# A change to a kernel

A Trainium2 kernel in raw Bass. Each change is traced through the code before it is run; then its result is given, and at the end why.

## The inputs

The reference program's inputs, by name, type and shape:

~~~text
x: float32 [4, 256, 512]
ctx_4096: float32 [4, 64, 512]
g_xattn: float32 [2]
g_ffn: float32 [2]
L0_xattn_Wq: float32 [512, 4096]
L0_xattn_bq: float32 [4096]
L0_xattn_Wkv: float32 [512, 2048]
L0_xattn_bkv: float32 [2048]
L0_xattn_Wo: float32 [4096, 512]
L0_xattn_bo: float32 [512]
L0_ffn_w_gate_up: float32 [2752, 512]
L0_ffn_w_down: float32 [512, 1376]
L1_xattn_Wq: float32 [512, 4096]
L1_xattn_Wk: float32 [512, 1024]
L1_xattn_Wv: float32 [512, 1024]
L1_xattn_Wo: float32 [4096, 512]
L1_xattn_q_norm_w: float32 [128]
L1_xattn_k_norm_w: float32 [128]
L1_ffn_base_W: float32 [512, 512]
L1_ffn_gate_W: float32 [28, 512]
L1_ffn_lora_A: float32 [28, 8, 512]
L1_ffn_lora_B: float32 [28, 512, 8]
~~~

## The kernel

This version passes the check below. Parts that the changes do not touch are left out, as marked.

~~~python
import math
import concourse.bass as bass
from concourse import mybir
from contextlib import ExitStack
F32 = mybir.dt.float32
F32R = mybir.dt.float32r
ALU = mybir.AluOpType
ACT = mybir.ActivationFunctionType
AX = mybir.AxisListType
PART = 128
BATCH, SEQ, HID = 4, 256, 512
CTX = 64
CH = HID // PART
NT = BATCH * SEQ // PART
HD = 128
NKV = 8
GH = 4
# ... lines 18 to 20 left out
NEXP, RANK = 28, 8
LR = NEXP * RANK
LN_EPS, RMS_EPS = 1e-5, 1e-6
# ... lines 24 to 27 left out
def f(ap):
    return ap.bitcast(F32)
def mm3(pe, out, w, m, start, stop):
    pe.matmul(out, w[1], m[0], start=start, stop=False)
    pe.matmul(out, w[0], m[1], start=False, stop=False)
    return pe.matmul(out, w[0], m[0], start=False, stop=stop)
# ... lines 34 to 44 left out
class LayerNorm:
# ... lines 46 to 54 left out
    def pool_rstd(self, pool, c, t):
# ... lines 56 to 58 left out
        pool.tensor_scalar(k.ln_nb[:, t:t + 1], k.ln_mv[:, t, 0:1], -1.0, None, ALU.mult).then_inc(self.ms, 1)
        pool.wait_ge(self.ms, 2 * m + 1)
        pool.tensor_tensor(k.ln_rs[:, t:t + 1], k.ln_rs[:, t:t + 1], k.minus_half[:, 0:1], ALU.pow).then_inc(self.ms, 1)
        pool.wait_ge(self.ms, 2 * m + 2)
        pool.tensor_tensor(k.ln_nb[:, t:t + 1], k.ln_nb[:, t:t + 1], k.ln_rs[:, t:t + 1], ALU.mult).then_inc(self.rstd, 1)
    def act_norm(self, act, c, t):
        k, m = self.k, NT * c + t
        act.wait_ge(self.rstd, m + 1)
        if m >= 2:
            act.wait_ge(self.turned, m - 1)
        n = HID - 1 if c == 0 else HID
        act.activation(k.xn_tok[:, t % 2, 0:n], k.x[:, t, 0:n], ACT.Identity, bias=k.ln_nb[:, t:t + 1],
                       scale=k.ln_rs[:, t:t + 1]).then_inc(self.xn, 1)
# ... lines 72 to 79 left out
    def act_hi(self, act, c, t, bank):
        k, m = self.k, NT * c + t
        act.wait_ge(self.turned, m + 1)
        act.activation(k.xnT[0][:, :, t * PART:(t + 1) * PART], bank.rearrange("p (c q) -> p c q", c=CH),
                       ACT.Copy).then_inc(self.hi_done, 1)
    def dve_lo(self, dve, c, t, bank):
        k, m = self.k, NT * c + t
        dve.wait_ge(self.hi_done, m + 1)
        dve.tensor_tensor(k.xnT[1][:, :, t * PART:(t + 1) * PART], bank.rearrange("p (c q) -> p c q", c=CH),
                          f(k.xnT[0][:, :, t * PART:(t + 1) * PART]), ALU.subtract).then_inc(self.split, 1)
def attn0_phase(nc, k, sem, ln):
    in_ctx, in_x, in_small = sem("in_ctx"), [sem(f"in_x{t}") for t in range(4)], sem("in_small")
    ident0, ident, gates, gbo_done, ctx_hi, ctx_lo, xn_one, bo_added = (
        sem(n) for n in ("ident0", "ident", "gates", "gbo", "ctx_hi", "ctx_lo", "xn_one", "bo_added"))
    kv_in, q_in, o_in, kv_hi, q_hi, o_hi, kv_lo, q_lo, o_lo, bias_in = (
        sem("a0_" + n) for n in ("kv_in", "q_in", "o_in", "kv_hi", "q_hi", "o_hi", "kv_lo", "q_lo", "o_lo", "bias_in"))
# ... lines 96 to 103 left out
    ORDER = sum(OWN_PREP.values(), []) + sum(NEXT_PREP.values(), [])
    FILLS, OWN = len(ORDER), sum(map(len, OWN_PREP.values()))
    HEAD = FILLS - OWN
    LN_TILES = 4
    HEAD_ORDER = [("kv", 0), ("kv", 1)] + [("wk", j) for j in range(8)] + [("vw", 0, 0)]
# ... lines 109 to 119 left out
    def place(base, fill):
        if base is None:
            at = slot = HEAD_ORDER.index(fill)
        else:
            at, slot = base + ORDER.index(fill), HEAD + ORDER.index(fill)
# ... lines 125 to 144 left out
    def sync(sp):
# ... lines 146 to 163 left out
        sp.wait_ge(q_lo, NKV * CONV["q"])
# ... lines 165 to 167 left out
    def gpsimd(pool):
# ... lines 169 to 171 left out
        def lo_piece(kind, g, i):
            s = piece(kind, i)
            pool.wait_ge(hi_of[kind], CONV[kind] * g + i + 1)
            pool.tensor_tensor(wts[kind][1][:, s], raw[kind][:, s], f(wts[kind][0][:, s]), ALU.subtract).then_inc(lo_of[kind], 1)
# ... lines 176 to 209 left out
        def body(g, nxt):
            for t in range(NT):
# ... lines 212 to 215 left out
                pool.tensor_tensor(p, p, spread(k.rinv0[:, t % 4, :]), ALU.mult).then_inc(p_ready, 1)
# ... lines 217 to 222 left out
                if isinstance(g, int) and g == 0:
                    pool.tensor_tensor(k.x[:, t, :], k.x[:, t, :], k.gbo[:, :], ALU.add).then_inc(bo_added, 1)
        pool.memset(k.ident[:, :], 0.0).then_inc(ident0, 1)
        pool.memset(k.minus_half[:, :], -0.5)
        pool.wait_ge(ident0, 1)
        pool.affine_select(out=k.ident[:, :], in_=k.ident[:, :], compare_op=ALU.not_equal, fill=1.0,
                           base=0, pattern=[[-1, PART]], channel_multiplier=1).then_inc(ident, 1)
        pool.wait_ge(ctx_hi, 1)
        pool.tensor_tensor(k.ctxT[1][:, :], k.xn_tok[:, :, :].rearrange("p a b -> p (a b)"), f(k.ctxT[0][:, :]),
                           ALU.subtract).then_inc(ctx_lo, 1)
# ... lines 233 to 244 left out
    def vector(dve):
        def head_kv():
# ... lines 247 to 250 left out
            dve.tensor_tensor(k.w_kv[1][:, :], k.raw_kv[:, 0:KVW], f(k.w_kv[0][:, :]), ALU.subtract).then_inc(kv_lo, CONV["kv"])
        def head_q():
# ... lines 253 to 261 left out
            dve.tensor_copy(k.w_q[0][:, :], k.raw_q[:, :]).then_inc(q_hi, CONV["q"])
            dve.wait_ge(q_hi, CONV["q"])
            dve.tensor_tensor(k.w_q[1][:, :], k.raw_q[:, :], f(k.w_q[0][:, :]), ALU.subtract).then_inc(q_lo, CONV["q"])
# ... lines 265 to 267 left out
        def prep(base, fill):
            (at, bank), kind = place(base, fill), fill[0]
            dve.wait_ge(prep_hi, at + 1)
# ... lines 271 to 288 left out
        def x_add(g, t):
# ... lines 290 to 292 left out
            dve.scalar_tensor_tensor(out=k.x[:, t, :], in0=o_bank[t % 2], scalar=k.gate[:, 0:1],
                                     in1=k.x[:, t, :], op0=ALU.mult, op1=ALU.add).then_inc(x_done, 1)
        def body(g, nxt):
            base = HEAD + FILLS * g
            for s in range(NT + 3):
# ... lines 298 to 316 left out
                if 2 <= s < NT + 2:
                    t = s - 2
                    dve.wait_ge(pt_hi, n - 1)
                    dve.tensor_tensor(k.pT0[1][:, t % 2, :], pt_bank[:, 0:256], f(k.pT0[0][:, t % 2, :]),
                                      ALU.subtract).then_inc(pt_lo, 1)
# ... lines 322 to 353 left out
    def scalar(act):
        def prep(base, fill):
            (at, bank), kind = place(base, fill), fill[0]
            act.wait_ge(prep_full, at + 1)
# ... lines 358 to 376 left out
        def body(g, nxt):
            base = HEAD + FILLS * g
            for s in range(NT + 3):
# ... lines 380 to 384 left out
                if 2 <= s < NT + 2:
                    act.wait_ge(pt_full, n - 1)
                    act.activation(k.pT0[0][:, s % 2, :], pt_bank[:, 0:256], ACT.Copy).then_inc(pt_hi, 1)
# ... lines 388 to 403 left out
        act.activation(k.gbo[:, :], k.bo[:, :], ACT.Copy, scale=k.gate[:, 0:1]).then_inc(gbo_done, 1)
# ... lines 405 to 420 left out
    def tensor(pe):
        def prep(base, fill, g):
            (at, bank), kind = place(base, fill), fill[0]
            if not (isinstance(at, int) and at < 3):
                pe.wait_ge(prep_free, at - 2)
# ... lines 426 to 432 left out
            elif kind == "wk":
                c, hp = divmod(fill[1], 2)
                if fill[1] == 0:
                    pe.wait_ge(prep_free, place(base, ("kv", 0))[0] + 1)
                    pe.wait_ge(q_lo, CONV["q"] * (g + 1))
# ... lines 438 to 497 left out
        pe.wait_ge(ident, 1)
# ... lines 499 to 514 left out
def ffn0_loads(k, sem):
# ... lines 516 to 543 left out
    def w_lo(eng, n):
        raw, hi, lo = chunk(n)
        eng.wait_ge(k.gu_whi, n + 1)
        eng.tensor_tensor(lo, raw, f(hi), ALU.subtract).then_inc(k.gu_wlo, 1)
    k.gu_whi = sem("f0_gu_whi")
    k.ffn0_gate_up, k.ffn0_down, k.ffn0_slices, k.ffn0_w_hi, k.ffn0_w_lo = gate_up, down, slices, w_hi, w_lo
def ffn0_phase(nc, k, sem, ln):
# ... lines 551 to 561 left out
    def ln_tiles(n):
        if 0 <= n < 3:
            return 1, 5 + n, o_bank[n]
        if IC + 1 <= n < IC + 5:
            return 2, n - IC - 1, o_bank[n - IC - 1]
        return None
    with nc.Block() as block:
# ... lines 569 to 581 left out
        def _(pool):
            def dn(i):
# ... lines 584 to 586 left out
                pool.tensor_tensor(k.w_dn[1][p, i, :], raw[p, (i - i0) * HID:(i - i0 + 1) * HID],
                                   f(k.w_dn[0][p, i, :]), ALU.subtract).then_inc(dn_lo, 1)
            for n, (half, i) in enumerate(STEPS):
# ... lines 590 to 597 left out
                pool.tensor_tensor(k.hT[1][p, i, :], k.f_h[p, n % 2, :], f(k.hT[0][p, i, :]), ALU.subtract).then_inc(h_lo, 1)
# ... lines 599 to 603 left out
        def _(dve):
# ... lines 605 to 613 left out
            for n, (half, i) in enumerate(STEPS):
# ... lines 615 to 621 left out
                dve.scalar_tensor_tensor(out=k.f_a[p, s, :], in0=k.f_tanh[p, s, :], scalar=1.0, in1=gate_bank[s][p, :],
                                         op0=ALU.add, op1=ALU.mult).then_inc(a_done, 1)
# ... lines 624 to 626 left out
                dve.scalar_tensor_tensor(out=k.f_h[p, s, :], in0=k.f_a[p, s, :], scalar=0.5, in1=up_bank[s][p, :],
                                         op0=ALU.mult, op1=ALU.mult).then_inc(h_done, 1)
# ... lines 629 to 632 left out
                if i == IC - 1:
                    for j in range(4):
                        dve.wait_ge(o_full, 4 * half + j + 1)
                        t = 4 * half + j
                        dve.scalar_tensor_tensor(out=k.x[:, t, :], in0=o_bank[j][:, :], scalar=k.gate[:, 2:3],
                                                 in1=k.x[:, t, :], op0=ALU.mult, op1=ALU.add).then_inc(x_done, 1)
# ... lines 639 to 646 left out
        def _(act):
            def hi(n):
# ... lines 649 to 651 left out
                act.activation(k.hT[0][p, i, :], k.f_h[p, n % 2, :], ACT.Copy).then_inc(h_hi, 1)
# ... lines 653 to 696 left out
def attn1_loads(k, sem):
# ... lines 698 to 701 left out
    def split_kv(dve):
        dve.wait_ge(k.a1_in["kv"], 16)
        dve.tensor_copy(k.w_kv[0][:, :], raw["kv"]).then_inc(k.a1_kv_whi, 2)
        dve.wait_ge(k.a1_kv_whi, 2)
        dve.tensor_tensor(k.w_kv[1][:, :], raw["kv"], f(k.w_kv[0][:, :]), ALU.subtract).then_inc(k.a1_kv_wlo, 2)
    k.a1_kv_whi, k.a1_kv_wlo = sem("a1_kv_whi"), sem("a1_kv_wlo")
# ... lines 708 to 721 stand in the diff
    def sems(*names):
        return [sem("a1_" + n) for n in names]
# ... lines 724 to 742 stand in the diff
            "q": [w[:, :, :].rearrange("p a b -> p (a b)") for w in k.w_q],
            "o": [w[:, :, :].rearrange("p a b -> p (a b)") for w in k.w_o]}
    cols = {"kv": CH * 2 * HD, "q": CH * GH * HD, "o": GH * HID}
    raw = {"kv": k.raw_kv, "q": k.raw_q, "o": k.raw_o}
    arrived = k.a1_in
    whi, wlo = {"kv": kv_whi, "q": q_whi, "o": o_whi}, {"kv": kv_wlo, "q": q_wlo, "o": o_wlo}
    def y_start(b):
        return (0, 8, 15, 23)[b]
    def y_bank(b, kind, j=0):
        order = ["kv"] + (["cx"] if b % 2 == 0 else []) + ["q0", "q1", "pv0", "pv1", "d0", "d1"]
# ... lines 753 to 766 stand in the diff
        return ap.rearrange("p (b k) -> p b k", b=2)
# ... lines 768 to 775 stand in the diff
    def weights(kind, g, i):
        s = piece(kind, i)
        if kind == "kv" and isinstance(g, int) and g == NKV:
            c = slice(2 * i, 2 * i + 2)
            return k.raw_ag[:, c, :], k.w_ag[0][:, c, 0:LR + NEXP], k.w_ag[1][:, c, 0:LR + NEXP]
# ... lines 781 to 787 left out
    ffn1 = Ffn1(k, sem, ln, free={"kv": kv_wlo, "q": q_wlo, "exp": exp_done, "scores": s_full, "w_kv": kv_full,
                                  "turned": t_split, "x": x_added, "whi": kv_whi}, conv=CONV, units=UNITS)
    with nc.Block() as block:
# ... lines 791 to 801 left out
        def _(pool):
            def p_scale(n, j):
# ... lines 804 to 806 left out
                pool.tensor_tensor(p, p, k.rinv[:, stat(j)].unsqueeze(2).to_broadcast([PART, 2, KEYS]),
                                   ALU.mult).then_inc(p_scaled_pool, 1)
            def body(g, first, nxt):
                for b in range(BATCH):
                    n = BATCH * g + b
                    pool.wait_ge(ssk_ready, n + 1)
                    pool.tensor_tensor(k.rk[:, :], k.ssk[:, :], k.rms_eps[:, 0:3], ALU.add).then_inc(rk_ms, 1)
                    pool.wait_ge(rk_ms, n + 1)
                    pool.tensor_tensor(k.rk[:, :], k.rk[:, :], k.minus_half[:, 0:3], ALU.pow).then_inc(rk_ready, 1)
# ... lines 816 to 826 stand in the diff
                for t in range(4, NT):
                    ln.pool_rstd(pool, 3, t)
            loop(pool, body, tail)
        @block.vector
        def _(dve):
            def w_lo(kind, g, i):
                src, hi, lo = weights(kind, g, i)
                dve.wait_ge(whi[kind], CONV[kind] * g + i + 1)
                dve.tensor_tensor(lo, src, f(hi), ALU.subtract).then_inc(wlo[kind], 1)
            def t_lo(n, b, j):
                hp, kt = divmod(j, 3)
                bank = x_bank(b, "t", j)
                dve.wait_ge(t_hi, 6 * (n - 1) + j + 1)
# ... lines 840 to 842 left out
                else:
                    for i in range(2):
                        last = dve.tensor_tensor(k.pT[0][halves[1 - i], 2, 2 * hp + i, :], bank[halves[i], 0:SEQ],
                                                 f(k.pT[0][halves[i], 2, 2 * hp + i, :]), ALU.subtract)
                last.then_inc(t_split, 1)
            def pv_lo(n, b, hp):
                dve.wait_ge(pv_hi, 2 * (n - 1) + hp + 1)
                dve.tensor_tensor(k.oT[1][:, 2 * hp:2 * hp + 2, :],
                                  y_bank(b, "pv", hp)[:, :].rearrange("p (h q) -> p h q", h=2),
                                  f(k.oT[0][:, 2 * hp:2 * hp + 2, :]), ALU.subtract).then_inc(pv_split, 1)
            def x_add(n, b, j):
                t = 2 * ((b - 1) % BATCH) + j
# ... lines 855 to 868 stand in the diff
                if j == 0:
                    dve.wait_ge(rq_ready, n + 1)
                dve.wait_ge(mx_ready, 4 * n + j + 1)
                dve.scalar_tensor_tensor(out=k.nb[:, stat(j)], in0=k.mx[:, stat(j)], scalar=-1.0, in1=k.rq[:, stat(j)],
                                         op0=ALU.mult, op1=ALU.mult).then_inc(nb_ready, 1)
            def scale_p(n, j):
                tile, hp = PAIRS[j]
                dve.wait_ge(exp_done, 4 * n + j + 1)
                dve.reciprocal(k.rinv[:, stat(j)], k.rs[:, stat(j)]).then_inc(rinv_ready, 1)
# ... lines 878 to 886 stand in the diff
                    n, prev = BATCH * g + b, not (first and b == 0)
                    dve.wait_ge(kv_hi, n + 1)
                    bank = y_bank(b, "kv")[:, :].rearrange("p (t n) -> p t n", t=2)
                    dve.tensor_tensor(k.v[1][:, b, 0:2, :], bank[:, :, HD:2 * HD], f(k.v[0][:, b, 0:2, :]),
                                      ALU.subtract).then_inc(kv_split, 1)
                    if b % 2 == 0:
                        dve.wait_ge(cx_hi, 2 * g + b // 2 + 1)
                        for i in range(2):
                            for half in (slice(0, 64), slice(64, PART)):
# ... lines 896 to 898 left out
                        last.then_inc(cx_split, 1)
# ... lines 900 to 905 left out
                    for i in range(nk):
                        last = dve.tensor_tensor_reduce(k.dump[:, 2 * GH + i, :], k.k_raw[:, i, :], k.k_raw[:, i, :], 1.0, 0.0,
                                                        ALU.mult, ALU.add, k.ssk[:, i:i + 1])
                    last.then_inc(ssk_ready, 1)
                    if not nxt and b >= 2:
                        ln.dve_stats(dve, 3, 2 * b - 4)
                        ln.dve_stats(dve, 3, 2 * b - 3)
                    if not prev:
                        ln.dve_stats(dve, 2, 6)
# ... lines 915 to 920 stand in the diff
                    last.then_inc(k_scaled, 1)
# ... lines 922 to 934 stand in the diff
                                                    in1=f(k.kT[0][:, b, CTX:KEYS]), op0=ALU.mult, op1=ALU.subtract)
                    if b % 2 == 0:
                        for at in (slice(0, CTX), slice(KEYS, KEYS + CTX)):
                            last = dve.scalar_tensor_tensor(
# ... lines 939 to 951 stand in the diff
                    if split_next:
                        w_lo("kv", g + 1, 0)
                    scale_p(n, 0)
                    if split_next:
                        w_lo("kv", g + 1, 1)
                    if prev:
                        x_add(n, b, 0)
                    for i, tile in enumerate(ln_tiles(n)):
# ... lines 960 to 978 left out
            def tail(n):
# ... lines 980 to 998 left out
                dve.wait_ge(x_added, 2 * n - 1)
# ... lines 1000 to 1004 left out
                dve.wait_ge(x_added, 2 * n)
# ... lines 1006 to 1022 left out
            dve.tensor_tensor(flat["q"][1][:, :], raw["q"][:, :], f(flat["q"][0][:, :]),
                              ALU.subtract).then_inc(wlo["q"], CONV["q"])
            dve.wait_ge(stats_set, 1)
            loop(dve, body, tail)
        @block.scalar
        def _(act):
            def t_evac(n, b, j):
                hp, kt = divmod(j, 3)
                bank = x_bank(b, "t", j)
                act.wait_ge(t_full, 6 * (n - 1) + j + 1)
                if kt < 2:
                    last = act.activation(k.pT[0][:, kt, 2 * hp:2 * hp + 2, :], bank.rearrange("p (h q) -> p h q", h=2), ACT.Copy)
                else:
                    for i in range(2):
                        last = act.activation(k.pT[0][halves[i], 2, 2 * hp + i, :], bank[halves[i], 0:SEQ], ACT.Copy)
                last.then_inc(t_hi, 1)
            def pv_evac(n, b, hp):
# ... lines 1040 to 1045 stand in the diff
                act.activation(hi, src, ACT.Copy).then_inc(whi[kind], 1)
            def body(g, first, nxt):
                for b in range(BATCH):
                    n, prev = BATCH * g + b, not (first and b == 0)
                    split_next = b == BATCH - 1
                    act.wait_ge(kv_full, n + 1)
                    bank = y_bank(b, "kv")[:, :].rearrange("p (t n) -> p t n", t=2)
                    act.activation(k.k_raw[:, 0:2, :], bank[:, :, 0:HD], ACT.Copy)
                    act.activation(k.v[0][:, b, 0:2, :], bank[:, :, HD:2 * HD], ACT.Copy).then_inc(kv_hi, 1)
                    if b % 2 == 0:
                        act.wait_ge(cx_full, 2 * g + b // 2 + 1)
                        act.activation(k.k_raw[:, 2, :], y_bank(b, "cx")[:, 0:HD], ACT.Copy)
                        for i in range(2):
                            for half in (slice(0, 64), slice(64, PART)):
                                last = act.activation(k.v[0][half, b + i, 2, :],
                                                      y_bank(b, "cx")[64 * i:64 * i + 64, HD:2 * HD], ACT.Copy)
                        last.then_inc(cx_hi, 1)
# ... lines 1063 to 1076 stand in the diff
                    if b % 2 == 0:
                        for at in (slice(0, CTX), slice(KEYS, KEYS + CTX)):
                            last = act.activation(k.kT[0][:, b:b + 2, at], two(bank[:, SEQ:SEQ + 2 * CTX]),
                                                  ACT.Copy, scale=k.qkw[:, 0:1])
# ... lines 1081 to 1096 stand in the diff
                        if split_next and j == 2:
                            w_hi("q", g + 1, 2)
                            w_hi("q", g + 1, 3)
                        if b == 0 and j == 3:
                            if not first:
                                act.wait_ge(d_full, 2 * n)
# ... lines 1103 to 1111 stand in the diff
                        if j == 1:
                            for i, tile in enumerate(ln_tiles(n)):
                                ln.act_hi(act, *tile, ln_bank(b, i))
            def tail(n):
                ffn1.act_ag(act, 0)
# ... lines 1117 to 1136 left out
                for s in range(3, NT):
# ... lines 1138 to 1142 left out
                    if s == 3:
                        ln.act_norm(act, 3, 7)
                ffn1.act_hgT(act, NT - 1)
            loop(act, body, tail)
        @block.tensor
        def _(pe):
            def turn(n, b, j, alone=False):
                hp, kt = divmod(j, 3)
# ... lines 1151 to 1162 stand in the diff
                    pe.wait_ge(t_split, 6 * (n - 1) + j - 1)
                bank = x_bank(b, "t", j)
                if kt == 2:
                    for tile in range(2):
                        last = pe.transpose(bank[:, tile * PART:(tile + 1) * PART],
                                            p_pair(tile, hp)[:, SEQ:SEQ + 2 * CTX], k.ident[:, :])
                else:
                    for hh in range(2):
                        for tile in range(2):
                            last = pe.transpose(bank[:, (2 * hh + tile) * PART:(2 * hh + tile + 1) * PART],
                                                k.p1[:, tile, 2 * hp + hh, CTX * hh + kt * PART:CTX * hh + (kt + 1) * PART],
                                                k.ident[:, :])
                last.then_inc(t_full, 1)
            def p_v(n, b, hp, alone=False):
# ... lines 1177 to 1183 stand in the diff
                for w in (k.v[1], k.v[0]):
                    last = pe.matmul(y_bank(b, "pv", hp)[:, :], w[:, pb, 2, :], k.pT[0][:, 2, 2 * hp:2 * hp + 2, :],
                                     start=False, stop=w is k.v[0])
                last.then_inc(pv_full, 1)
            def out(n, b, j):
                pe.wait_ge(pv_split, 2 * n)
                for h in range(GH):
                    last = mm3(pe, y_bank(b, "d", j)[:, :], [w[:, h, j * PART:(j + 1) * PART] for w in k.oT],
                               [w[:, h, :] for w in k.w_o], h == 0, h == GH - 1)
                last.then_inc(d_full, 1)
            def scores(n, b, j):
# ... lines 1195 to 1206 stand in the diff
                for b in range(BATCH):
                    n, prev = BATCH * g + b, not (first and b == 0)
                    deep = not (first and b < 2)
                    if b == 0:
                        pe.wait_ge(kv_wlo, CONV["kv"] * (g + 1))
                    if deep:
                        pe.wait_ge(x_added, 2 * (n - 2) + 1)
                    for tile in range(2):
                        t = 2 * b + tile
                        for c in range(CH):
                            last = mm3(pe, y_bank(b, "kv")[:, tile * 256:tile * 256 + 256],
                                       [w[:, c, t * PART:(t + 1) * PART] for w in k.xnT],
                                       [w[:, c, :] for w in w_kv3], c == 0, c == CH - 1)
                    last.then_inc(kv_full, 1)
                    if deep:
                        pe.wait_ge(x_added, 2 * (n - 2) + 2)
                    if b % 2 == 0:
                        for c in range(CH):
                            last = mm3(pe, y_bank(b, "cx")[:, 0:256], [w[:, c, b * CTX:(b + 2) * CTX] for w in ctx4],
                                       [w[:, c, :] for w in w_kv3], c == 0, c == CH - 1)
# ... lines 1227 to 1246 stand in the diff
                        turn(n, b, 5)
                        p_v(n, b, 0)
                        pe.wait_ge(t_split, 6 * (n - 1) + 5)
                    pe.wait_ge(k_scaled, n + 1)
                    nk = 3 if b % 2 == 0 else 2
# ... lines 1252 to 1273 stand in the diff
                        if b == 1:
                            pe.wait_ge(o_wlo, CONV["o"] * (g + 1))
                        out(n, b, 0)
                    scores(n, b, 2)
                    if prev:
                        out(n, b, 1)
# ... lines 1280 to 1289 stand in the diff
                turn(n, 0, 4, alone=True)
                turn(n, 0, 5, alone=True)
                pe.wait_ge(x_added, 2 * (n - 1))
                p_v(n, 0, 0, alone=True)
                ffn1.pe_ag(pe, 2)
                p_v(n, 0, 1, alone=True)
                ffn1.pe_base(pe, 2)
# ... lines 1297 to 1302 left out
                pe.wait_ge(x_added, 2 * n - 1)
                ln.pe_turn(pe, 3, 5, ffn1.ln_bank(5))
                ffn1.pe_low_rank(pe, 1)
                for s in range(3, NT):
                    if s == 4:
                        pe.wait_ge(x_added, 2 * n)
# ... lines 1309 to 1319 left out
def ffn1_loads(k, sem):
    k.f1_in = {"kv": k.a1_in["kv"], "q": k.a1_in["q"], "o": sem("f1_in_o")}
    def load(sp, kind):
        done = k.f1_in[kind]
        if kind == "kv":
            sp.dma_start(k.raw_kv[:, 0:CH * (LR + NEXP)], k.d["w_ag"]).then_inc(done, 16)
        elif kind == "q":
            sp.dma_start(k.raw_q[:, :], k.d["w_base"]).then_inc(done, 16)
        else:
            sp.dma_start(k.raw_o[:, 0:HID], k.d["w_b"][0:PART, :]).then_inc(done, 16)
            sp.dma_start(k.raw_o[0:LR - PART, HID:2 * HID], k.d["w_b"][PART:LR, :]).then_inc(done, 16)
    k.ffn1_load = load
def ffn1_views(k):
# ... lines 1333 to 1342 stand in the diff
        ap = small[:, at[0]:at[0] + n]
        at[0] += 16 * math.ceil(n / 16)
        return ap.bitcast(dtype) if dtype else ap
    def twice(n, dtype=None):
# ... lines 1347 to 1351 left out
class Ffn1:
    def __init__(self, k, sem, ln, free, conv, units):
        self.k, self.ln, self.free, self.conv, self.units = k, ln, free, conv, units
        (self.b_hi, self.b_lo, self.pad, self.ag_full, self.ag_out, self.o_full, self.t_full, self.t_hi, self.t_lo,
         self.x_done, self.stored, self.route, self.t_gap, self.exp_done, self.hg_done, self.iota_set) = (
            sem("f1_" + n) for n in ("b_hi", "b_lo", "pad", "ag_full", "ag_out", "o_full", "t_full", "t_hi", "t_lo",
# ... lines 1358 to 1369 left out
    def pool_weights(self, pool):
# ... lines 1371 to 1379 left out
        pool.tensor_copy(k.w_b[0][0:low, 1, :], k.raw_o[0:low, HID:2 * HID]).then_inc(self.b_hi, 1)
        pool.wait_ge(self.b_hi, 1)
        pool.tensor_tensor(k.w_b[1][:, 0, :], k.raw_o[:, 0:HID], f(k.w_b[0][:, 0, :]), ALU.subtract)
        pool.tensor_tensor(k.w_b[1][0:low, 1, :], k.raw_o[0:low, HID:2 * HID], f(k.w_b[0][0:low, 1, :]),
                           ALU.subtract).then_inc(self.b_lo, 1)
# ... lines 1385 to 1391 left out
    def dve_top(self, dve, s):
# ... lines 1393 to 1396 left out
        dve.tensor_scalar(k.gap[u], k.top[u][:, 1:2], k.top[u][:, 0:1], None, ALU.subtract).then_inc(self.t_gap, 1)
        self.link(dve, dve.max_index(k.idx[u], k.top[u], logits))
        self.link(dve, dve.tensor_copy(k.idxf[u], k.idx[u][:, 0:2]))
    def dve_gates(self, dve, s):
# ... lines 1401 to 1409 left out
        if s >= 2:
            dve.wait_ge(self.t_full, s - 1)
        dve.tensor_tensor(k.hg[:, u, :].rearrange("p (e r) -> p e r", r=RANK),
                          k.ag[:, u, 0:LR].rearrange("p (e r) -> p e r", r=RANK),
                          k.gm[u].unsqueeze(2).to_broadcast([PART, NEXP, RANK]), ALU.mult).then_inc(self.hg_done, 1)
    def dve_hgT(self, dve, s):
        k, u, low = self.k, s % 2, LR - PART
        dve.wait_ge(self.t_hi, s + 1)
        dve.tensor_tensor(k.hgT[1][:, u, 0, :], self.t_bank[:, 0:PART], f(k.hgT[0][:, u, 0, :]), ALU.subtract)
        dve.tensor_tensor(k.hgT[1][0:low, u, 1, :], self.t_bank[0:low, PART:2 * PART], f(k.hgT[0][0:low, u, 1, :]),
                          ALU.subtract).then_inc(self.t_lo, 1)
    def dve_out(self, dve, t):
        k = self.k
        dve.wait_ge(self.o_full, t + 1)
        dve.scalar_tensor_tensor(out=k.x[:, t, :], in0=self.o_bank[t % 3], scalar=k.gate[:, 3:4], in1=k.x[:, t, :],
                                 op0=ALU.mult, op1=ALU.add).then_inc(self.x_done, 1)
    def act_ag(self, act, s):
# ... lines 1427 to 1430 left out
        act.activation(k.ag[:, s % 2, :], self.ag_bank[:, 0:256], ACT.Copy).then_inc(self.ag_out, 1)
    def act_exp(self, act, s):
        k, u = self.k, s % 2
        act.wait_ge(self.t_gap, s + 1)
        act.activation(k.eg[u], k.gap[u], ACT.Exp).then_inc(self.exp_done, 1)
    def act_hgT(self, act, s):
        k, u, low = self.k, s % 2, LR - PART
        act.wait_ge(self.t_full, s + 1)
        act.activation(k.hgT[0][:, u, 0, :], self.t_bank[:, 0:PART], ACT.Copy)
        act.activation(k.hgT[0][0:low, u, 1, :], self.t_bank[0:low, PART:2 * PART], ACT.Copy).then_inc(self.t_hi, 1)
# ... lines 1441 to 1454 left out
    def pe_base(self, pe, s):
        k = self.k
        tok = slice(s * PART, (s + 1) * PART)
        if s == 0:
            pe.wait_ge(self.free["q"], self.conv["q"] * (NKV + 1))
        if s == 1:
            pe.wait_ge(self.free["exp"], 4 * self.units)
        if s >= 3:
            pe.wait_ge(self.x_done, s - 2)
        for c in range(CH):
            mm3(pe, self.o_bank[s % 3], [w[:, c, tok] for w in k.xnT], [w[:, c, :] for w in k.w_base], c == 0, False)
    def pe_hgT(self, pe, s):
# ... lines 1467 to 1473 left out
        pe.transpose(self.t_bank[0:low, PART:2 * PART], k.hg[:, s % 2, PART:LR], k.ident[:, :]).then_inc(self.t_full, 1)
# ... lines 1475 to 1482 left out
def build(nc, d, out):
    k = Kernel()
    k.d = d
    with ExitStack() as stack:
        def sem(name):
            return stack.enter_context(nc.semaphore(name))
        def sb(scope, name, shape, dtype=F32):
            return scope.enter_context(nc.sbuf_tensor(name, [PART] + shape, dtype, align_bytes=64))
        def pair(scope, name, shape):
            return [sb(scope, name + part, shape, F32R) for part in ("_hi", "_lo")]
        k.x = sb(stack, "x", [NT, HID])
        k.ctxT = pair(stack, "ctxT", [CH * BATCH * CTX])
        k.xnT = pair(stack, "xnT", [CH, BATCH * SEQ])
        k.ident = sb(stack, "ident", [PART])
        k.minus_half = sb(stack, "minus_half", [16])
# ... lines 1498 to 1501 left out
        k.psum = stack.enter_context(nc.psum_tensor("psum", [PART, 8 * 512], F32))
        k.bank = [k.psum[:, n * 512:(n + 1) * 512] for n in range(8)]
# ... lines 1504 to 1508 left out
        ln = LayerNorm(k, sem)
# ... lines 1510 to 1584 left out
~~~

## The check

Each version is built for the chip and then run in the instruction-level simulator with its race detector on. The run must end, and the outputs must be finite and agree with the reference within bounds. A version can fail by a data race, a semaphore race, a deadlock, NaN or inf, wrong values, a read of memory that it has not written, or a refusal by the build. The simulator fills memory that was never written with NaN and refuses most reads of bytes that still belong to an earlier tile. The race detector takes semaphore waits and drains, with what follows from them, as order. Queue order serves between TensorE's matmuls and transposes, except in the row-tile case below; on another engine it does not order a compute instruction's write after an earlier compute instruction's read, whatever the distance. It also counts as data races, when nothing orders them, two engines on one PSUM bank and 32-partition quadrant, reads included; two matmuls from different row tiles of one tiling mode into one bank and quadrant; and two Pool instructions in which different Q7 cores both read or both write the same 16 partitions, the cores being counted from each operand's start partition. A wait on an engine's compute instruction covers its earlier compute instructions. Most reads of SBUF or PSUM bytes last written under another tensor's name are refused, padding included.

## Change 1, to the kernel above

~~~diff
--- before.py
+++ after.py
@@ -708,14 +708,14 @@
     k.attn1_load, k.attn1_split_kv = load, split_kv
 def attn1_buffers(k, scope, sb, pair):
     k.w_q, k.w_o = pair(scope, "w1q", [CH, GH * HD]), pair(scope, "w1o", [GH, HID])
-    k.qT = pair(scope, "qT1", [2, GH, PART])
+    k.qT = pair(scope, "qT1", [GH, SEQ])
     k.kT = pair(scope, "kT1", [BATCH, CTX + SEQ + CTX])
     k.v = pair(scope, "v1", [BATCH, 3, HD])
     k.pT = pair(scope, "pT1", [3, GH, SEQ])
     k.oT = pair(scope, "oT1", [GH, SEQ])
-    k.q_raw, k.k_raw = sb(scope, "q_raw", [2, GH * HD]), sb(scope, "k_raw", [3, HD])
+    k.q_sq, k.k_raw = sb(scope, "q_sq", [2, 2 * SEQ]), sb(scope, "k_raw", [3, HD])
     k.p1 = sb(scope, "p1", [2, GH, SEQ + CTX])
-    k.dump, k.rms_eps = sb(scope, "dump", [2 * GH + 3, HD]), sb(scope, "rms_eps", [2 * GH])
+    k.dump, k.rms_eps, k.one = sb(scope, "dump", [2 * GH + 3, HD]), sb(scope, "rms_eps", [3]), sb(scope, "one", [1])
     k.ssk, k.rk = sb(scope, "ssk", [3]), sb(scope, "rk", [3])
     k.ssq, k.rq, k.mx, k.nb, k.rs, k.rinv = (sb(scope, n, [2 * GH]) for n in ("ssq", "rq", "mx", "nb", "rs", "rinv"))
 def attn1_phase(nc, k, sem, ln):
@@ -724,19 +724,19 @@
     q_whi, o_whi, q_wlo, o_wlo = sems("q_whi", "o_whi", "q_wlo", "o_wlo")
     kv_whi, kv_wlo = k.a1_kv_whi, k.a1_kv_wlo
     kv_full, kv_hi, kv_split, cx_full, cx_hi, cx_split = sems("kv_full", "kv_hi", "kv_split", "cx_full", "cx_hi", "cx_split")
-    q_full, q_copied, pv_full, pv_hi, pv_split, d_full, x_added = sems(
-        "q_full", "q_copied", "pv_full", "pv_hi", "pv_split", "d_full", "x_added")
-    t_full, t_hi, t_split, kt_full, kt_hi, kt_split, qt_full, qt_hi, qt_split = sems(
-        "t_full", "t_hi", "t_split", "kt_full", "kt_hi", "kt_split", "qt_full", "qt_hi", "qt_split")
-    ssk_ready, rk_ms, rk_ready, k_scaled, ssq_ready, rq_ms, rq_ready = sems(
-        "ssk", "rk_ms", "rk", "k_scaled", "ssq", "rq_ms", "rq")
+    q_full, q_squared, pv_full, pv_hi, pv_split, d_full, x_added = sems(
+        "q_full", "q_squared", "pv_full", "pv_hi", "pv_split", "d_full", "x_added")
+    t_full, t_hi, t_split, kt_full, kt_hi, kt_split, qt_hi, qt_split = sems(
+        "t_full", "t_hi", "t_split", "kt_full", "kt_hi", "kt_split", "qt_hi", "qt_split")
+    ssk_ready, rk_ms, rk_ready, k_scaled, ssq_full, ssq_ready, rq_ready = sems(
+        "ssk", "rk_ms", "rk", "k_scaled", "ssq_full", "ssq", "rq")
     s_full, mx_ready, nb_ready, exp_done, rinv_ready, p_scaled, stats_set, p_scaled_pool = sems(
         "s_full", "mx", "nb", "exp", "rinv", "p_scaled", "stats_set", "p_scaled_pool")
     CONV = {"kv": 2, "q": 4, "o": 4}
     KEYS, UNITS = SEQ + CTX, NKV * BATCH
     bx, by = k.bank[4:6], k.bank[6:8]
     halves = (slice(0, 64), slice(64, PART))
-    PAIRS = [(0, 0), (0, 1), (1, 0), (1, 1)]
+    PAIRS = [(0, 0), (1, 0), (0, 1), (1, 1)]
     ctx4 = [w[:, :].rearrange("p (c n) -> p c n", c=CH) for w in k.ctxT]
     w_kv3 = [w[:, :].rearrange("p (c n) -> p c n", c=CH) for w in k.w_kv]
     flat = {"kv": k.w_kv,
@@ -753,14 +753,14 @@
         name = kind if kind in ("kv", "cx") else f"{kind}{j}"
         return by[(y_start(b) + order.index(name)) % 2]
     def x_bank(b, kind, j=0):
-        at = {"t": j, "k": 6, "q": 7 + j}[kind]
-        return bx[(9 * b + at) % 2]
+        at = {"t": j, "k": 6, "ssq": 7}[kind]
+        return bx[at % 2]
     def ln_tiles(n):
         if not isinstance(n, int):
             return []
         return {0: [(2, 6), (2, 7)], UNITS - 2: [(3, 0), (3, 1)], UNITS - 1: [(3, 2), (3, 3)]}.get(n, [])
     def ln_bank(b, i):
-        return bx[(9 * b + 1 + i) % 2] if b < BATCH else bx[i]
+        return bx[i]
     def s_pair(j):
         return k.psum[:, (j % 2) * 1024:(j % 2) * 1024 + 1024].rearrange("p (h n) -> p h n", h=2)[:, :, 0:KEYS]
     def two(ap):
@@ -768,8 +768,7 @@
     def p_pair(tile, hp):
         return k.p1[:, tile, 2 * hp:2 * hp + 2, :].rearrange("p h n -> p (h n)")
     def stat(j):
-        tile, hp = PAIRS[j]
-        return slice(tile * GH + 2 * hp, tile * GH + 2 * hp + 2)
+        return slice(2 * j, 2 * j + 2)
     def piece(kind, i):
         n = cols[kind] // CONV[kind]
         return slice(i * n, (i + 1) * n)
@@ -816,11 +815,10 @@
                     for tile in ln_tiles(n):
                         ln.pool_rstd(pool, *tile)
                     pool.wait_ge(ssq_ready, n + 1)
-                    pool.tensor_tensor(k.rq[:, :], k.ssq[:, :], k.rms_eps[:, :], ALU.add).then_inc(rq_ms, 1)
-                    pool.wait_ge(rq_ms, n + 1)
-                    pool.tensor_tensor(k.rq[:, :], k.rq[:, :], k.minus_half[:, 0:8], ALU.pow).then_inc(rq_ready, 1)
+                    pool.tensor_tensor(k.rq[:, :], k.ssq[:, :], k.minus_half[:, 0:8], ALU.pow).then_inc(rq_ready, 1)
                     p_scale(n, 0)
             pool.memset(k.rms_eps[:, :], HD * RMS_EPS)
+            pool.memset(k.one[:, :], 1.0)
             pool.memset(k.ssk[:, :], 1.0).then_inc(stats_set, 1)
             def tail(n):
                 ffn1.pool_weights(pool)
@@ -855,14 +853,11 @@
                 dve.wait_ge(d_full, 2 * (n - 1) + j + 1)
                 dve.scalar_tensor_tensor(out=k.x[:, t, :], in0=y_bank(b, "d", j)[:, :], scalar=k.gate[:, 1:2],
                                          in1=k.x[:, t, :], op0=ALU.mult, op1=ALU.add).then_inc(x_added, 1)
-            def q_squares(n, b, tile):
-                dve.wait_ge(q_copied, 2 * n + tile + 1)
-                for h in range(GH):
-                    q = k.q_raw[:, tile, h * HD:(h + 1) * HD]
-                    last = dve.tensor_tensor_reduce(k.dump[:, tile * GH + h, :], q, q, 1.0, 0.0, ALU.mult, ALU.add,
-                                                    k.ssq[:, tile * GH + h:tile * GH + h + 1])
-                if tile == 1:
-                    last.then_inc(ssq_ready, 1)
+            def q_lo(n, b, hp):
+                dve.wait_ge(qt_hi, 2 * n + hp + 1)
+                dve.tensor_tensor(k.qT[1][:, 2 * hp:2 * hp + 2, :],
+                                  y_bank(b, "q", hp)[:, :].rearrange("p (h q) -> p h q", h=2),
+                                  f(k.qT[0][:, 2 * hp:2 * hp + 2, :]), ALU.subtract).then_inc(qt_split, 1)
             def row_max(n, j):
                 dve.wait_ge(s_full, 4 * n + j + 1)
                 dve.tensor_reduce(k.mx[:, stat(j)], s_pair(j), AX.X, ALU.max).then_inc(mx_ready, 1)
@@ -878,9 +873,9 @@
                 if j == 0:
                     return
                 dve.wait_ge(rinv_ready, 4 * n + j + 1)
-                for h in (2 * hp, 2 * hp + 1):
-                    last = dve.tensor_scalar(k.p1[:, tile, h, :], k.p1[:, tile, h, :],
-                                             k.rinv[:, tile * GH + h:tile * GH + h + 1], None, ALU.mult)
+                for hh in range(2):
+                    p = k.p1[:, tile, 2 * hp + hh, :]
+                    last = dve.tensor_scalar(p, p, k.rinv[:, 2 * j + hh:2 * j + hh + 1], None, ALU.mult)
                 last.then_inc(p_scaled, 1)
             def body(g, first, nxt):
                 for b in range(BATCH):
@@ -915,6 +910,7 @@
                         ln.dve_stats(dve, 2, 7)
                     if prev:
                         t_lo(n, b, 1)
+                    q_lo(n, b, 0)
                     dve.wait_ge(rk_ready, n + 1)
                     for i in range(nk):
                         last = dve.tensor_scalar(k.k_raw[:, i, :], k.k_raw[:, i, :], k.rk[:, i:i + 1], None, ALU.mult)
@@ -922,13 +918,14 @@
                     if prev:
                         t_lo(n, b, 2)
                         t_lo(n, b, 3)
-                    q_squares(n, b, 0)
+                    q_lo(n, b, 1)
                     if prev:
                         t_lo(n, b, 4)
                         t_lo(n, b, 5)
-                    q_squares(n, b, 1)
-                    if prev:
                         pv_lo(n, b, 0)
+                    dve.wait_ge(ssq_full, n + 1)
+                    dve.tensor_scalar(k.ssq[:, :], x_bank(b, "ssq")[:, 0:2 * GH], HD * RMS_EPS, None,
+                                      ALU.add).then_inc(ssq_ready, 1)
                     dve.wait_ge(kt_hi, n + 1)
                     bank = x_bank(b, "k")
                     last = dve.scalar_tensor_tensor(out=k.kT[1][:, b, CTX:KEYS], in0=bank[:, 0:SEQ], scalar=k.qkw[:, 0:1],
@@ -939,13 +936,8 @@
                                 out=k.kT[1][:, b:b + 2, at], in0=two(bank[:, SEQ:SEQ + 2 * CTX]), scalar=k.qkw[:, 0:1],
                                 in1=f(k.kT[0][:, b:b + 2, at]), op0=ALU.mult, op1=ALU.subtract)
                     last.then_inc(kt_split, 1)
-                    for tile in range(2):
-                        dve.wait_ge(qt_hi, 2 * n + tile + 1)
-                        dve.tensor_tensor(k.qT[1][:, tile, :, :],
-                                          x_bank(b, "q", tile)[:, :].rearrange("p (h q) -> p h q", h=GH),
-                                          f(k.qT[0][:, tile, :, :]), ALU.subtract).then_inc(qt_split, 1)
-                        if prev and tile == 0:
-                            pv_lo(n, b, 1)
+                    if prev:
+                        pv_lo(n, b, 1)
                     split_next = b == BATCH - 1
                     row_max(n, 0)
                     row_max(n, 1)
@@ -1040,6 +1032,12 @@
                 act.wait_ge(pv_full, 2 * (n - 1) + hp + 1)
                 act.activation(k.oT[0][:, 2 * hp:2 * hp + 2, :],
                                y_bank(b, "pv", hp)[:, :].rearrange("p (h q) -> p h q", h=2), ACT.Copy).then_inc(pv_hi, 1)
+            def q_hi(n, b, hp):
+                act.wait_ge(q_full, 2 * n + hp + 1)
+                act.activation(k.qT[0][:, 2 * hp:2 * hp + 2, :],
+                               y_bank(b, "q", hp)[:, :].rearrange("p (h q) -> p h q", h=2), ACT.Copy).then_inc(qt_hi, 1)
+            def q_square(b, hp):
+                act.activation(k.q_sq[:, hp, :], y_bank(b, "q", hp)[:, :], ACT.Square).then_inc(q_squared, 1)
             def w_hi(kind, g, i):
                 src, hi, _ = weights(kind, g, i)
                 act.wait_ge(arrived[kind], 16 * g + 16)
@@ -1063,14 +1061,14 @@
                     for j in range(6):
                         if prev:
                             t_evac(n, b, j)
-                            if j == 5:
-                                pv_evac(n, b, 0)
                         if split_next and j in (2, 4):
                             w_hi("kv", g + 1, j // 2 - 1)
                         if j in (1, 3):
-                            act.wait_ge(q_full, 2 * n + j // 2 + 1)
-                            act.activation(k.q_raw[:, j // 2, :], y_bank(b, "q", j // 2)[:, :], ACT.Copy)\
-                               .then_inc(q_copied, 1)
+                            q_hi(n, b, j // 2)
+                        if j in (1, 5):
+                            q_square(b, j // 4)
+                    if prev:
+                        pv_evac(n, b, 0)
                     act.wait_ge(kt_full, n + 1)
                     bank = x_bank(b, "k")
                     last = act.activation(k.kT[0][:, b, CTX:KEYS], bank[:, 0:SEQ], ACT.Copy, scale=k.qkw[:, 0:1])
@@ -1081,16 +1079,10 @@
                     last.then_inc(kt_hi, 1)
                     if split_next:
                         w_hi("q", g + 1, 0)
-                    for tile in range(2):
-                        act.wait_ge(qt_full, 2 * n + tile + 1)
-                        act.activation(k.qT[0][:, tile, :, :],
-                                       x_bank(b, "q", tile)[:, :].rearrange("p (h q) -> p h q", h=GH),
-                                       ACT.Copy).then_inc(qt_hi, 1)
-                        if prev and tile == 0:
-                            pv_evac(n, b, 1)
-                        if tile == 0:
-                            for late in ln_tiles(n):
-                                ln.act_norm(act, *late)
+                    if prev:
+                        pv_evac(n, b, 1)
+                    for late in ln_tiles(n):
+                        ln.act_norm(act, *late)
                     if split_next:
                         w_hi("q", g + 1, 1)
                     for j, (tile, hp) in enumerate(PAIRS):
@@ -1103,9 +1095,9 @@
                             for i in range(CONV["o"]):
                                 w_hi("o", g, i)
                         act.wait_ge(nb_ready, 4 * n + j + 1)
-                        for h in (2 * hp, 2 * hp + 1):
-                            i = tile * GH + h
-                            last = act.activation(k.p1[:, tile, h, :], s_pair(j)[:, h % 2, :], ACT.Exp,
+                        for hh in range(2):
+                            i = 2 * j + hh
+                            last = act.activation(k.p1[:, tile, 2 * hp + hh, :], s_pair(j)[:, hh, :], ACT.Exp,
                                                   bias=k.nb[:, i:i + 1], scale=k.rq[:, i:i + 1],
                                                   accum_out=k.rs[:, i:i + 1])
                         last.then_inc(exp_done, 1)
@@ -1151,12 +1143,12 @@
                 if kt == 0:
                     if hp == 0:
                         pe.wait_ge(p_scaled_pool, n)
-                    pe.wait_ge(p_scaled, 3 * (n - 1) + 2 + hp)
+                    pe.wait_ge(p_scaled, 3 * (n - 1) + 1 + 2 * hp)
                 if ln_tiles(n - 1) and j < 2:
                     c, t = ln_tiles(n - 1)[j]
                     pe.wait_ge(ln.split, NT * c + t + 1)
                 elif j < 2:
-                    pe.wait_ge(qt_split, 2 * n - 1 + j)
+                    pe.wait_ge(ssq_ready if j else kt_split, n)
                 elif j == 4:
                     pe.wait_ge(t_split, 6 * (n - 1) + 4)
                 elif j == 3 or alone and j == 2:
@@ -1177,7 +1169,8 @@
                 pb = (b - 1) % BATCH
                 pe.wait_ge(t_split, 6 * (n - 1) + 3 * (hp + 1))
                 if not alone:
-                    pe.wait_ge(q_copied, 2 * n + hp + 1)
+                    pe.wait_ge(qt_split, 2 * n + hp + 1)
+                    pe.wait_ge(q_squared, 2 * n + hp + 1)
                 for kt in range(2):
                     mm3(pe, y_bank(b, "pv", hp)[:, :], [w[:, pb, kt, :] for w in k.v],
                         [w[:, kt, 2 * hp:2 * hp + 2, :] for w in k.pT], kt == 0, False)
@@ -1195,12 +1188,12 @@
                 tile, hp = PAIRS[j]
                 if j == 0:
                     pe.wait_ge(kt_split, n + 1)
-                if hp == 0:
-                    pe.wait_ge(qt_split, 2 * n + tile + 1)
+                if tile == 0:
+                    pe.wait_ge(qt_split, 2 * n + hp + 1)
                 if not (isinstance(n, int) and 4 * n + j < 2):
                     pe.wait_ge(exp_done, 4 * n + j - 1)
                 for hh in range(2):
-                    last = mm3(pe, s_pair(j)[:, hh, :], [w[:, tile, 2 * hp + hh, :] for w in k.qT],
+                    last = mm3(pe, s_pair(j)[:, hh, :], [w[:, 2 * hp + hh, tile * PART:(tile + 1) * PART] for w in k.qT],
                                [w[:, b, CTX * (1 - hh):CTX * (1 - hh) + KEYS] for w in k.kT], True, True)
                 last.then_inc(s_full, 1)
             def body(g, first, nxt):
@@ -1227,20 +1220,23 @@
                         last.then_inc(cx_full, 1)
                     if b == 0:
                         pe.wait_ge(q_wlo, CONV["q"] * (g + 1))
-                    for tile in range(2):
+                    for hp in range(2):
                         if prev:
-                            turn(n, b, 2 * tile)
-                            turn(n, b, 2 * tile + 1)
+                            turn(n, b, 2 * hp)
+                            turn(n, b, 2 * hp + 1)
                         if b % 2 == 0:
-                            pe.wait_ge(kv_split if tile == 0 else cx_split, n + 1 if tile == 0 else 2 * g + b // 2 + 1)
-                        elif tile == 1:
+                            pe.wait_ge(kv_split if hp == 0 else cx_split, n + 1 if hp == 0 else 2 * g + b // 2 + 1)
+                        elif hp == 1:
                             pe.wait_ge(kv_split, n + 1)
-                        t = 2 * b + tile
-                        for c in range(CH):
-                            if prev and tile == 0 and c == CH - 1:
-                                pe.wait_ge(t_split, 6 * (n - 1) + 1)
-                            last = mm3(pe, y_bank(b, "q", tile)[:, :], [w[:, c, t * PART:(t + 1) * PART] for w in k.xnT],
-                                       [w[:, c, :] for w in k.w_q], c == 0, c == CH - 1)
+                        bank = y_bank(b, "q", hp)
+                        for hh in range(2):
+                            h = 2 * hp + hh
+                            for c in range(CH):
+                                if prev and hp == 0 and hh == 1 and c == CH - 1:
+                                    pe.wait_ge(t_split, 6 * (n - 1) + 1)
+                                last = mm3(pe, bank[:, hh * SEQ:(hh + 1) * SEQ],
+                                           [w[:, c, h * HD:(h + 1) * HD] for w in k.w_q],
+                                           [w[:, c, b * SEQ:(b + 1) * SEQ] for w in k.xnT], c == 0, c == CH - 1)
                         last.then_inc(q_full, 1)
                     if prev:
                         turn(n, b, 4)
@@ -1252,22 +1248,23 @@
                     for i in range(nk):
                         last = pe.transpose(x_bank(b, "k")[:, i * PART:(i + 1) * PART], k.k_raw[:, i, :], k.ident[:, :])
                     last.then_inc(kt_full, 1)
-                    for tile in range(2):
-                        pe.wait_ge(q_copied, 2 * n + tile + 1)
-                        if tile == 1:
-                            pe.wait_ge(kt_split, n + 1)
-                        elif prev:
-                            pe.wait_ge(t_split, 6 * n)
-                        for h in range(GH):
-                            last = pe.transpose(x_bank(b, "q", tile)[:, h * PART:(h + 1) * PART],
-                                                k.q_raw[:, tile, h * HD:(h + 1) * HD], k.ident[:, :])
-                        last.then_inc(qt_full, 1)
-                        if prev and tile == 0:
-                            p_v(n, b, 1)
+                    if not prev:
+                        pe.wait_ge(stats_set, 1)
+                    else:
+                        pe.wait_ge(t_split, 6 * n)
+                    pe.wait_ge(q_squared, 2 * n + 2)
+                    for j, (tile, hp) in enumerate(PAIRS):
+                        for hh in range(2):
+                            at = hh * SEQ + tile * PART
+                            last = pe.matmul(x_bank(b, "ssq")[:, 2 * j + hh:2 * j + hh + 1], k.q_sq[:, hp, at:at + PART],
+                                             k.one[:, :], start=True, stop=True)
+                    last.then_inc(ssq_full, 1)
+                    if prev:
+                        p_v(n, b, 1)
                     scores(n, b, 0)
                     scores(n, b, 1)
                     if ln_tiles(n):
-                        pe.wait_ge(qt_split, 2 * n + 2)
+                        pe.wait_ge(ssq_ready, n + 1)
                     for i, tile in enumerate(ln_tiles(n)):
                         ln.pe_turn(pe, *tile, ln_bank(b, i))
                     if prev:
@@ -1280,10 +1277,10 @@
                     scores(n, b, 3)
             def tail(n):
                 ffn1.pe_ag(pe, 0)
-                ffn1.pe_base(pe, 0)
                 turn(n, 0, 0, alone=True)
                 turn(n, 0, 1, alone=True)
                 ffn1.pe_ag(pe, 1)
+                ffn1.pe_base(pe, 0)
                 turn(n, 0, 2, alone=True)
                 turn(n, 0, 3, alone=True)
                 ffn1.pe_base(pe, 1)
@@ -1333,10 +1330,10 @@
     k.raw_ag = k.raw_kv[:, 0:CH * (LR + NEXP)].rearrange("p (c n) -> p c n", c=CH)
     k.w_ag = [w[:, :].rearrange("p (c n) -> p c n", c=CH) for w in k.w_kv]
     k.w_base = k.w_q
-    k.w_b = [w[:, :, :, :].rearrange("p t h q -> p t (h q)") for w in k.qT]
+    k.w_b = [w[:, :, :].rearrange("p (t h) q -> p t (h q)", t=2) for w in k.qT]
     spare = k.kT[0][:, :, :].rearrange("p b n -> p (b n)")
     k.hgT = [spare[:, i * 512:(i + 1) * 512].rearrange("p (u c n) -> p u c n", u=2, c=2) for i in range(2)]
-    k.ag, k.hg = k.q_raw[:, :, 0:256], k.q_raw[:, :, 256:256 + LR]
+    k.ag, k.hg = k.q_sq[:, :, 0:256], k.q_sq[:, :, 256:256 + LR]
     small = k.dump[:, :, :].rearrange("p a b -> p (a b)")
     at = [0]
     def cut(n, dtype=None):
~~~

### Trace

1. Hunks in diff order.
 - Buffers: `qT` becomes `[GH, SEQ]`, `q_raw` becomes `q_sq [2, 512]`, `rms_eps` shrinks to 3 columns, `one [1]` is new.
 - Semaphores: `q_copied`, `qt_full`, `rq_ms` go; `q_squared`, `ssq_full` come. `PAIRS` is reordered.
 - `x_bank`: t uses j, k uses 6, ssq uses 7, all modulo 2; `ln_bank` becomes `bx[i]`; `stat(j)` becomes columns 2j to 2j+1.
 - Pool: `rq` is one pow; `k.one` is set to 1.0.
 - DVE: `q_squares` is replaced by `q_lo`; `ssq` comes from PSUM plus epsilon; `scale_p` is reindexed; the old qT split loop goes.
 - ACT: `q_hi` and `q_square` join the t loop; the `pv_evac` calls move; exp is reindexed.
 - PE: waits in `turn`, `p_v` and `scores` change; q is projected already transposed; matmuls against ones give ssq; `pe_base(0)` moves in the tail.
 - Views: `w_b`, `ag`, `hg` are recut.

2. Shapes. The q matmul takes `w[:, c, h*HD:(h+1)*HD]` (128 by 128) and `xnT[:, c, b*SEQ:(b+1)*SEQ]` (N = 256), writing columns hh*256 onward of one 512-column bank. This gives q transposed, head dimension on partitions. The hh = 1 start clears has_written for the whole bank, but group hh = 0 is finished by then. `scores` takes `w[:, 2hp+hh, tile*128:...]` as stationary operand, 128 tokens. The shapes agree.

3. Ssq. The stationary operand `q_sq[:, hp, at:at+128]` has K = head dimension and M = tokens; `one` is [128, 1]; the output is column 2j+hh. For j = 1, (tile, hp) = (1, 0), at = 128 or 384, columns 2 and 3. Exp uses i = 2j+hh with head 2hp+hh, so bias, scale and sum match. Each start=True clears bits, not data, and no later add follows. Epsilon is added once, then pow. The values hold.

4. Does anyone read `one` before it is written? The Pool memset precedes the `ssk` memset that increments `stats_set`; PE has `pe.wait_ge(stats_set, 1)` in the first unit. A wait on a compute instruction covers earlier compute instructions of that engine. `rms_eps[:, 0:3]` fits three columns.

5. X banks. The order is t0 bx0, t1 bx1, t2 bx0, t3 bx1, t4 bx0, t5 bx1, k bx0, ssq bx1. At n = 5, t0 waits `kt_split` 5 (k of unit 4), t1 waits `ssq_ready` 5, t2 follows the mid-projection wait `t_split` 25, t3 waits 26, t4 waits 28, k waits 29, ssq waits 30. Every predecessor on the bank is covered. LN tiles at n = 0 go on bx0 (after `kt_split` 1, waited on in `scores`) and bx1 (after `ssq_ready` 1); the next unit's turns wait for `ln.split`. At the end, n = 32 uses the LN tiles of unit 31 in the same way.

6. Is `qT[0]` overwritten while unit n-1's scores still read it? `q_hi` waits `q_full` 2n+hp+1, whose matmuls follow `scores(n-1, b, 3)` on PE, and TensorE matmuls complete in order. DVE's read in `q_lo(n-1)` precedes those scores through `qt_split`. The same chain covers `q_sq`, whose unit n-1 reads are PE matmuls. `rq` and `ssq` reuse is covered by `rq_ready` on DVE, and by `q_squared` then `ssq_full` then `ssq_ready` from ACT to Pool.

7. Y banks. At b = 0, q0 and pv0 share by0 (positions 2 and 4), q1 and pv1 share by1. `p_v` waits both `qt_split` 2n+hp+1 and `q_squared` 2n+hp+1, so PE's overwrite follows both readers. Unit 1 has no deep wait, but PE passed `q_squared` 2 and `qt_split` 2 in unit 0, so its kv matmul on by0 is ordered too.

8. Deadlock? For a middle unit, PE needs `t_split` +4 for t4. DVE reaches `t_lo` 3 after `q_lo(0)`, k scaling and `t_lo` 2; ACT has by then only needed q0 and t0 to t3, all issued earlier by PE. `q_lo(1)` needs `q_full` 2n+2, issued before turn 4. `pv_lo(0)` needs p_v 0, issued before the k transposes. `ssq_full` needs `q_squared` 2n+2, which ACT gives after t5 and before `pv_evac(0)`. No cycle appears in the printed lines.

9. PSUM readers against each other. A q bank now has three reads: ACT `q_hi`, ACT `q_square`, DVE `q_lo`. Which order holds between the last two? The ACT loop at j = 1 with n = 0:
 - `q_hi(n, b, 0)`: waits `q_full` 1, reads by0, increments `qt_hi` to 1.
 - `q_square(b, 0)`: `act.activation(k.q_sq[:, hp, :], y_bank(b, "q", hp)[:, :], ACT.Square)`: no wait, reads by0, increments `q_squared`.

 DVE runs `dve.wait_ge(qt_hi, 2 * n + hp + 1)`, here 1, then `tensor_tensor` reading `y_bank(b, "q", 0)`, which is by0. The increment is on the instruction before the square, so DVE's wait does not cover the square.

10. Could another wait order them? From square to q_lo: `q_squared` is waited on only by PE, in `p_v` and before ssq. DVE's earlier waits (`kv_hi`, `cx_hi`, `t_hi`) concern ACT instructions before `q_hi(0)`; its later waits come too late. `rk_ready` follows `q_lo(0)` and comes from Pool. Lines 900 to 905 are not shown, but they precede `ssk_ready`, and no printed DVE line before `q_lo(0)` waits on the square. From q_lo to square: ACT does not wait on `qt_split`, and nothing stands between `q_hi(0)` and `q_square(0)` at j = 1. The pair is unordered in both directions.

11. Does read against read count? The Trainium skill's PSUM page says two different engines on one bank and quadrant collide, ScalarE read with VectorE read included, and the check counts such reads. Both operands span all 128 partitions and the full 512 columns, so every quadrant is shared. The kv evacuation differs: `k_raw` is copied first, and only the last ACT read increments `kv_hi`.

12. The second pair. At hp = 1 in unit 0 there is no t evacuation; `q_hi(1)` at j = 3 is followed by `q_square(b, 1)` at j = 5 with no wait between. DVE's `q_lo(n, b, 1)` waits only `qt_hi` 2. Same defect on by1. In later units the t4 and t5 evacuations lie between, but turn 4 waits `t_split` +4, which precedes `q_lo(1)`, so no order comes from there.

13. Remaining places. `w_b` from `(t h) q` with t = 2 gives [2, 512], as before. `ag` and `hg` end at column 480 of 512. In the tail, `pe_base(0)` keeps its own wait on the q weights; the ffn1 banks are in omitted lines.

14. Weighing. Shapes, values, reuse and progress hold in the printed lines. The fault met first is in unit 0: ScalarE's Square and VectorE's low-part subtraction read the same q bank in all quadrants with no order between them, and this recurs each unit. The expected failure is a PSUM bank conflict reported as a data race.

Verdict before the run: it fails with a data race (chance of passing: 5 in 100).

### Result

The version failed with a data race.

~~~text
PsumBankConflict: PSUM bank conflict (core 0): DVE READ(psum) and the earlier Activation READ(psum) both use PSUM bank 6, partitions 0-31, and nothing orders them: the earlier instruction is Activation instruction #662 and engine DVE is only synchronized with Activation instructions through #661.
Prior Instruction I-5750 : ACT Activation out=[dt.float32@q_sq_set:[[1024, 128], [1, 512]]] in=[dt.float32@psum_set+3072:[[4096, 128], [1, 512]], 0, 1, 0] func=ActivationFunctionType.Square  update:S[a1_q_squared]++1
Current Instruction I-4350 : DVE TensorTensor wait:S[a1_qt_hi]>=1 out=[dt.float32r@qT1_lo_set:[[1024, 128], [1, 512]]] in=[dt.float32@psum_set+3072:[[4096, 128], [1, 512]], dt.float32@qT1_hi_set:[[1024, 128], [1, 512]]] op=AluOpType.subtract  update:S[a1_qt_split]++1
~~~

## Trying a fix

Steps 9 and 12 found it: #662 is `q_square(b, 0)`, while `a1_qt_hi` >= 1 reaches only #661, `q_hi`. Bank 6 is by0. Squaring before each `q_hi` lets `qt_hi` cover both reads for both pairs, without making `q_lo` wait for the t5 evacuation.

~~~diff
--- before.py
+++ after.py
@@ -1035,4 +1035,5 @@
             def q_hi(n, b, hp):
                 act.wait_ge(q_full, 2 * n + hp + 1)
+                q_square(b, hp)
                 act.activation(k.qT[0][:, 2 * hp:2 * hp + 2, :],
                                y_bank(b, "q", hp)[:, :].rearrange("p (h q) -> p h q", h=2), ACT.Copy).then_inc(qt_hi, 1)
@@ -1066,6 +1067,4 @@
                         if j in (1, 3):
                             q_hi(n, b, j // 2)
-                        if j in (1, 5):
-                            q_square(b, j // 4)
                     if prev:
                         pv_evac(n, b, 0)
~~~

The increment of `qt_hi` now follows both ScalarE reads, so `q_lo` is ordered after them on either q bank. `q_squared` keeps two increments a unit and only comes earlier; PE's `p_v` still waits for `qt_split`, which covers `q_hi`. The second square overwrites `q_sq` after `q_full`, hence after the old ssq matmuls. No new wait can close a cycle. A hidden fault in the tail or omitted lines remains the main risk. Chance of passing: 85 in 100.

The patched version passed the check.

The run confirms that nothing else fails the check, both q banks included; the patched version was not run on a chip. The patch cures the fault with no wait added: each `qt_hi` increment now follows both ScalarE reads. It gives up the overlap of the square with `q_lo`, and the change's placing of the second square after the t5 evacuation. The `q_squared` wait in `p_v` is now redundant, since `qt_split` covers the square. The printed lines show no other place to mend.

## Why change 1 failed

The rule that decides the case is that two engines on one bank and quadrant collide, reads included. It is in the check and on the Trainium skill's PSUM page. There, ScalarE read with VectorE read raised the error on 20 of 20 executes, with mostly wrong data, so on a chip the results can be wrong if the reads overlap.

Before the change, the q bank had one reader, the ACT copy to `q_raw`. The squares read SBUF.

The trace in hindsight. Steps 9 and 10 decided it, and both hold: the wait stops one instruction short of the Square, and neither direction has an order. Step 12's second pair, on by1, follows from the same code but is not named by the message; the patched version orders it too. Step 10 leaned partly on lines left out before `ssk_ready`, and the message settles that they give no order. Step 13 left the ffn1 banks to unseen lines. Recounted and right: waits 25, 26, 28, 29 and 30 at n = 5, and column 480. The pass supports step 8's finding of no deadlock: the patch adds no wait, though it moves the squares earlier.

To carry over. When a change adds an access of a PSUM bank, a read included, check that it is ordered against every access by another engine to the same bank and quadrant. A wait on a compute instruction's semaphore covers that instruction and the earlier compute instructions of its engine, not an access placed after it.
